# A change to a kernel

A Trainium2 kernel in raw Bass. Each change is traced through the code before it is run; then its result is given, and at the end why.

## The inputs

From the reference program:

~~~python
kernel_name = 'mk_adaln_attn_ffn_d1_seqx_r4_95f5b3'
~~~

The reference program's inputs, by name, type and shape:

~~~text
x: float32 [64, 64, 256]
condB_deltat: float32 [64]
itok_B_0_2: int32 [64]
L0_cond_amplitudes: float32 [64]
L0_cond_frequencies: float32 [64]
L0_attn_W_qkv: float32 [768, 256]
L0_attn_W_o: float32 [256, 256]
L0_attn_log_gamma: float32 [16]
L0_cond2_W1: float32 [256, 64]
L0_cond2_b1: float32 [64]
L0_cond2_v: float32 [64]
L0_ffn_clip_x: float32 [1]
L0_ffn_clip_down: float32 [1]
L0_ffn_w_gate: float32 [704, 256]
L0_ffn_w_up: float32 [704, 256]
L0_ffn_w_down: float32 [256, 704]
~~~

## The kernel

This version passes the check below. Parts that the changes do not touch are left out, as marked.

~~~python
from contextlib import ExitStack
import numpy as np
import concourse.bass as bass
from concourse import mybir
ALU = mybir.AluOpType
ACT = mybir.ActivationFunctionType
AX = mybir.AxisListType
F32 = mybir.dt.float32
F32R = mybir.dt.float32r
BF16 = mybir.dt.bfloat16
I32 = mybir.dt.int32
I8 = mybir.dt.int8
P = 128
B, S, D = 64, 64, 256
NH, DK = 16, 16
NA = 64
NI = 704
TOK = B * S
DC = D // P
HC = NH // DC
QR = HC // 2
HW = D // 2
PP = 4
TG = PP * P
G = TOK // TG
NPAIR = TOK // P
IC = -(-NI // P)
LAST = IC - 1
IH = NI - LAST * P
TB = 1024
NB = TOK // TB
U = 2 * LAST + 1
V = LAST + 1
LENT = ((5,), (1, 4, 5), (1, 3, 4), (0, 2, 4))
ACT_ROWS = {(0, 2): 3, (0, 3): 4, (0, 5): 5, (1, 2): 6, (2, 0): 7}
POOL_ROWS = {(0, 3): 3, (0, 4): 4, (1, 1): 5, (1, 2): 6, (2, 1): 7}
POOL_WIDENS = (1, 3, 5)
QMAX = 127.0
LN_EPS = 1e-5
NEG = 1e30
TWO_PI = 2.0 * np.pi
PI_1 = 6.28125
PI_2 = float(np.float32(np.floor((TWO_PI - PI_1) * 2**20) / 2**20))
PI_3 = TWO_PI - PI_1 - PI_2
ROUND = 1.5 * 2.0**23
RSQRT_SEED = float(0x5F3759DF)
NEWTON = 3
def build(nc, x, x_t, row, kinds, cols, w_qkv_t, w_o_t, w_o, w1, w_gate, w_up, w_down, out):
    x_g = x.rearrange("b s d -> (b s) d").rearrange("(g p q) d -> g q p d", p=PP, q=P)
    out_u = out.rearrange("(c p) (n t) -> n p c t", p=P, t=512)
    xt_g = x_t.rearrange("(c p) (g t) -> g p c t", p=P, t=TG)
    cs_dram = nc.dram_tensor("cs_dram", [2, TOK], F32).ap()
    x1_dram = nc.dram_tensor("x1_dram", [D, TOK], F32).ap()
    x1_u = x1_dram.rearrange("(c p) (n t) -> n p c t", p=P, t=512)
    with ExitStack() as ctx:
        def sb(name, shape, dt=F32):
            return ctx.enter_context(nc.sbuf_tensor(name, shape, dt))
        def sem(name):
            return ctx.enter_context(nc.semaphore(name))
        psum = ctx.enter_context(nc.psum_tensor("psum", [P, 8 * 512], F32))
# ... lines 61 to 63 left out
        def carve(n):
            at[0] += n
            return arena[:, at[0] - n:at[0]]
# ... lines 67 to 87 left out
        def span(v):
            return 1024 if v < LAST else 512
        def hid_step(n, v):
            return arena[:, bass.ds(512 * (U * n + 2 * v), span(v))]
        hid_q = arena[:, :].bitcast(BF16).rearrange("p (n k) -> p n k", k=1024)
# ... lines 93 to 95 left out
        def raw(rows, cols, dt=F32):
            n = rows * cols * (1 if dt == I8 else 4) // 4
            at_raw[0] += n
            return pooled[:, at_raw[0] - n:at_raw[0]].bitcast(dt).rearrange("p (r d) -> p r d", r=rows)
# ... lines 100 to 155 left out
        d_amax = sb("d_amax", [P, 3, DC])
        gu_x = sb("gu_x", [P, 2, IC])
        q8 = sb("q8", [P, 2, DC * 512], I8)
        silu = sb("silu", [P, 4, 512])
# ... lines 160 to 191 left out
        rot_c, rot_left, rot_half, rot_done = sem("rot_chain"), sem("rot_left"), sem("rot_half"), sem("rot_done")
        xT_tr, xT_ok = sem("xT_tr"), sem("xT_ok")
        k_mm, kT_ok, q_mm, q_ok, pmask_ok = (sem(n) for n in ("k_mm", "kT_ok", "q_mm", "q_ok", "pmask_ok"))
        ksq_ok, var_mm, v_mm, v_ok = (sem(n) for n in ("ksq_ok", "var_mm", "v_mm", "v_ok"))
        attn_c, cond_c = sem("attn_chain"), sem("cond_chain")
        s_mm, dec_done, y_mm, yT_ok, o_mm, x1_done = (sem(n) for n in ("s_mm", "dec_done", "y_mm", "yT_ok", "o_mm", "x1_done"))
        x1T_tr, x1T0_ok, x1T1_ok, w1_mm, tanh_ok, sv_mm = (sem(n) for n in ("x1T_tr", "x1T0_ok", "x1T1_ok", "w1_mm", "tanh_ok", "sv_mm"))
        rs_ok, tables_ok = sem("rs_ok"), sem("tables_ok")
        ld_o_rows, w1o_mm, w1o_ok, gu_w_ok, y_act, y_dve = (sem(n) for n in ("ld_o_rows", "w1o_mm", "w1o_ok", "gu_w_ok", "y_act", "y_dve"))
        s_sub, ex_ok, p_ok, p_tr, pT_ok, pl_mm, pl_cp, pl_ok = (sem(n) for n in ("s_sub", "ex_ok", "p_ok", "p_tr", "pT_ok", "pl_mm", "pl_cp", "pl_ok"))
        gu_int, gu_tr, gu_ok, d_int, d_tr, dT_ok = (
            sem(n) for n in ("gu_int", "gu_tr", "gu_ok", "d_int", "d_tr", "dT_ok"))
        gate_w_ok, gx_ok = sem("gate_w_ok"), sem("gx_ok")
        xm_ok, xm_all, xs_ok = sem("xm_ok"), sem("xm_all"), sem("xs_ok")
        q8_ok, xq_ok, xq0_ok, g_mm, u_mm, silu_ok = (sem(n) for n in ("q8_ok", "xq_ok", "xq0_ok", "g_mm", "u_mm", "silu_ok"))
        up_ok, h_ok, hl_ok = sem("up_ok"), sem("h_ok"), sem("hl_ok")
        hm_done, hm_ok, hm_all, hs_ok = sem("hm_done"), sem("hm_ok"), sem("hm_all"), sem("hs_ok")
        scaled, fin_pool, hq_act = sem("scaled"), sem("fin_pool"), sem("hq_act")
        half_ok, xq1_ok = [sem(f"half_ok{i}") for i in range(2)], sem("xq1_ok")
        h8_act, h8_dve, hq_dve, hq_pool, d_mm, dc_ok, fin_ok, out_ok = (
            sem(n) for n in ("h8_act", "h8_dve", "hq_dve", "hq_pool", "d_mm", "dc_ok", "fin_ok", "out_ok"))
        x1_in_ok = [sem(f"x1_in_ok{u}") for u in range(2 * NB)]
        block = ctx.enter_context(nc.Block())
        SMALL = 16 * 2
        S_BANK = [4, 5, 6, 7]
        NS = DC * QR
        Y_BANK = [[bank[4], bank[5]], [bank[6], bank[7]]]
        K_BANK, Q_BANK, V_BANK = bank[0:2], bank[2:4], bank[0:2]
        scratch = bank[0].rearrange("q (i k) -> q i k", k=PP * NH)
        def o_bank(g, h):
            return bank[1 + h if g < G - 1 else 3 + 2 * h]
        def x1T_bank(c):
            return bank[2:4] if c < G - 1 else [bank[7], bank[6]]
        def pT_bank(c):
            return bank[2] if c < G - 2 else bank[4]
        def w1_bank(c):
            return bank[3] if c < G - 1 else bank[2]
        def sv_bank(c):
            return bank[2] if c < G - 1 else bank[4]
        def pool_bank(c):
            return bank[0:2]
        def last_pool_bank(k, b):
            return bank[2 + 2 * k + b][:, 0:TG // 2]
        def gu_bank(i, c):
            return bank[c if i else 6 + c][:, :].bitcast(BF16)
        def pool_rows(y, c):
            return y[:, :, TG * c:TG * c + TG].rearrange("q k (p b j) -> q b k p j", b=2, j=S)
        def y_psum(b, half):
            return Y_BANK[half][b][:, 0:D].rearrange("q (c n t) -> q c n t", c=DC, n=2)
        def y_part(y, b, half):
            return y[:, :, :].rearrange("q c (n b t) -> q b c n t", n=PP, b=2)[:, b, :, 2 * half:2 * half + 2, :]
        def gate_bank(v):
            return psum[:, 2048 * (v % 2):2048 * (v % 2) + span(v)]
        def up_bank(v):
            return psum[:, 2048 * (v % 2) + 1024:2048 * (v % 2) + 1024 + span(v)]
        def is_lent(n, v):
            return v in LENT[n]
        def own(n, v):
            return sum(not is_lent(m, w) for m in range(n + 1) for w in range(V if m < n else v)) + 1
        def lent(n, v):
            return sum(is_lent(m, w) for m in range(n + 1) for w in range(V if m < n else v)) + 1
        def made(engine, n, v):
            if is_lent(n, v):
                engine.wait_ge(hl_ok, lent(n, v))
            else:
                engine.wait_ge(h_ok, own(n, v))
        def before(n, v, steps):
            return divmod(V * n + v - steps, V)
        def silu_tile(n, v):
            return silus[(V * n + v) % len(silus)][:, 0:span(v)]
        def up_tile(n, v):
            return ups[(lent(n, v) - 1) % len(ups)][:, 0:span(v)]
        def pool_widens(n, v):
            return v in POOL_WIDENS and (n > 0 or v > 1)
        def dve_squeezes(n, v):
            return v == (1 if n else 2)
        def squeezed_by_act(n, v):
            done = sum(not dve_squeezes(m, w) for m in range(n + 1) for w in range(V if m < n else v + 1))
            return done + (0 if n < NB - 1 or v < V - 2 else 1 if v == V - 2 else -1)
        def squeezed_by_dve(n, v):
            return 1 + sum(dve_squeezes(m, w) for m in range(n + 1) for w in range(V if m < n else v + 1))
        def wait_squeezed(engine, n, v):
            if dve_squeezes(n, v):
                engine.wait_ge(h8_dve, squeezed_by_dve(n, v))
            else:
                engine.wait_ge(h8_act, squeezed_by_act(n, v))
        def widened_by_pool(n, v):
            return sum(pool_widens(m, w) for m in range(n + 1) for w in range(V if m < n else v + 1))
        def widened_by_dve(n, v):
            return 1 + sum(not pool_widens(m, w) for m in range(n + 1) for w in range(V if m < n else v + 1))
        def wait_widened(engine, n, v):
            if pool_widens(n, v):
                engine.wait_ge(hq_pool, widened_by_pool(n, v))
            else:
                engine.wait_ge(hq_dve, widened_by_dve(n, v))
# ... lines 287 to 306 left out
            def rows(g):
                sp.wait_ge(rot_done, g)
                sp.dma_start(xinT, xt_g[g]).then_inc(xin_in, 16)
            def cosines(g):
                for k in range(2):
                    sp.dma_start(cs_rows[:, k, :], cs_dram[k, bass.ds(TG * g, TG)].partition_broadcast(P)).then_inc(cs_in, 16)
            def residuals(g):
                sp.wait_ge(x1_done, 2 * g)
                sp.dma_start(xres[:, :, :], x_g[g]).then_inc(xres_in, 16)
            def store_x1(c):
                sp.wait_ge(x1T0_ok, c + 1)
                sp.wait_ge(x1T1_ok, c + 1)
                sp.dma_start(x1_u[c], x1T[:, :, :]).then_inc(x1_out, 16)
# ... lines 320 to 341 left out
            def last_out(u, c):
                sp.dma_start(out_u[u][:, c:c + 1, :], pooledT[:, c:c + 1, 512 * u:512 * u + 512]).then_inc(out_ok, 16)
# ... lines 344 to 357 left out
        def _(pool):
            count = [0]
            def link(ins):
                count[0] += 1
                ins.then_inc(pool_c, 1)
                pool.wait_ge(pool_c, count[0])
# ... lines 364 to 403 left out
            def low_x(g):
                for k in range(DC):
                    pool.wait_ge(xT_ok, DC * g + k + 1)
                    pool.tensor_tensor(xT_lo[:, k, :], xrotT[:, k, :], xT[:, k, :].bitcast(F32), ALU.subtract).then_inc(xl_ok, 1)
            def allowed(c):
                def by_kind(k):
                    return kind[:, k, PP * c:PP * c + PP].unsqueeze(2).to_broadcast([P, PP, S])
                def cols(k):
                    return base[:, k, :].unsqueeze(1).to_broadcast([P, PP, S])
# ... lines 413 to 440 left out
            def widen_rows(i, k):
                pool.wait_ge(q8_ok, i)
                pool.tensor_copy(xq[:, :, 512 * i:512 * i + 512], q8[:, k, :].rearrange("p (c t) -> p c t", c=DC)).then_inc(xq_ok, 1)
            for n in range(NB):
                for v in range(V):
# ... lines 446 to 451 left out
                    if is_lent(n, v):
                        pool.wait_ge(up_ok, lent(n, v))
                        pool.tensor_tensor(hid_step(n, v), up_tile(n, v), silu_tile(n, v), ALU.mult).then_inc(hl_ok, 1)
            for n in range(NB):
                for v in range(V):
# ... lines 457 to 465 left out
        def _(act):
# ... lines 467 to 471 left out
            act.wait_ge(lg_abs, 2)
            act.activation(lg[:, 2, :], lg[:, 1, :], ACT.Exp, scale=-1.0).then_inc(lg_exp, 1)
            count = [0]
            def link(ins):
                count[0] += 1
                ins.then_inc(act_c, 1)
                act.wait_ge(act_c, count[0])
            def integers(raw, ints_8, ints, inv, signal):
                for r in range(raw.shape[1]):
                    ins = act.activation(ints_8[:, r, :], raw[:, r, :], ACT.Identity, scale=inv[:, r:r + 1])
                link(ins)
                act.activation(ints, ints_8, ACT.Copy).then_inc(signal, 1)
            def gate_weights_last():
                act.wait_ge(gu_tr, 2)
                act.activation(gT[0][:, 1, :], gu_bank(0, 1)[:, 0:NI], ACT.Copy).then_inc(gate_w_ok, 1)
            def down_weights(part):
                act.wait_ge(d_tr, 1)
                if part == 0:
                    act.activation(dT[:, 0:4, :], bank[0][:, :].bitcast(BF16), ACT.Copy).then_inc(dT_ok, 1)
                    return
                last_rows = bank[1][:, :].bitcast(BF16)
                act.activation(dT[:, 4, :], last_rows[:, 0:D], ACT.Copy).then_inc(dT_ok, 1)
                for b in range(2):
                    half = slice(IH * b, IH * b + IH)
                    act.activation(dT[half, LAST, :], last_rows[half, D:2 * D], ACT.Copy).then_inc(dT_ok, 1)
            def k_copies(g, k):
                act.wait_ge(k_mm, DC * g + k + 1)
                act.activation(ksq[:, k, :], K_BANK[k][:, :], ACT.Square).then_inc(ksq_ok, 1)
                act.activation(kT[:, k, :], K_BANK[k][:, :], ACT.Copy).then_inc(kT_ok, 1)
            def q_copies(g, c):
                act.wait_ge(q_mm, DC * g + c + 1)
                for odd in range(2):
                    act.activation(qblk[:, c, odd, :], Q_BANK[c][:, :], ACT.Identity, scale=pmask[:, odd:odd + 1]).then_inc(q_ok, 1)
            def y_copy(g, half):
                act.wait_ge(y_mm, 2 * g + half + 1)
                if g == G - 1:
                    act.activation(y_part(y_all, 0, half), y_psum(0, half), ACT.Copy).then_inc(y_act, 1)
                for b in range(2):
                    if g == G - 1 and b == 1:
                        act.wait_ge(y_dve, half + 1)
                    act.activation(y_part(yT, b, half), y_psum(b, half), ACT.Copy).then_inc(yT_ok, 1)
            def next_x(g):
                act.wait_ge(rot_done, g + 1)
                act.wait_ge(v_mm, 2 * g)
                for k in range(DC):
                    act.activation(xT[:, k, :], xrotT[:, k, :], ACT.Copy).then_inc(xT_ok, 1)
            def x1_columns(c, k):
                act.wait_ge(x1T_tr, DC * c + k + 1)
                act.wait_ge(x1_out, 16 * c)
                act.activation(x1T[:, k, :], x1T_bank(c)[k][:, :], ACT.Copy).then_inc((x1T0_ok, x1T1_ok)[k], 1)
            def weights_t(c):
                act.wait_ge(p_tr, c + 1)
                act.activation(pT[:, :, :].rearrange("p q j -> p (q j)"), pT_bank(c)[:, 0:PP * S], ACT.Copy).then_inc(pT_ok, 1)
            def hidden_tanh(c):
                act.wait_ge(w1_mm, c + 1)
                act.activation(tanhT, w1_bank(c)[:, 0:TG // 2], ACT.Tanh, bias=b1_col[:, 0:1]).then_inc(tanh_ok, 1)
            def exponents(c):
                act.wait_ge(s_sub, c + 1)
                act.activation(ex[:, :, :], sm[:, :, :], ACT.Exp).then_inc(ex_ok, 1)
            def pooled_rows(c):
                act.wait_ge(pl_mm, c + 1)
                for b in range(2):
                    if c == G - 2:
                        act.wait_ge(pl_ok, G - 2 + b + 1)
                    act.activation(pool_rows(pooledT, c)[:, b], pool_bank(c)[b].rearrange("q (k p j) -> q k p j", k=DC, j=S),
                                   ACT.Copy).then_inc(pl_cp, 1)
            def last_pooled_rows():
                for k in range(DC):
                    for b in range(2):
                        act.wait_ge(pl_ok, G + 2 * k + b + 1)
                        act.activation(pool_rows(pooledT, G - 1)[:, b, k], last_pool_bank(k, b).rearrange("q (p j) -> q p j", j=S),
                                       ACT.Copy).then_inc(pl_cp, 1)
# ... lines 544 to 570 left out
            for g in range(G):
                c = g - 1
                if g + 1 < G and g:
                    next_x(g + 1)
                if g:
                    x1_columns(c, 0)
                    x1_columns(c, 1)
                if g >= 2 and g < G:
                    weights_t(c - 1)
                if g:
# ... lines 581 to 588 left out
                if g == 0:
                    next_x(1)
                if g + 1 < G and g != 1:
                    k_copies(g + 1, 0)
                    if g:
# ... lines 594 to 608 left out
                if g == 1:
                    act.activation(clip_s[:, 0, :], clip, ACT.Exp, scale=-1.0).then_inc(lg_exp, 1)
                    act.wait_ge(d_sc_ok, 1)
                    integers(raw_d, d_8, d_ints[:, :, :], d_amax[:, 1, :], d_int)
# ... lines 613 to 619 left out
            pooled_rows(G - 2)
            act.activation(table[:, :], f_col[:, :], ACT.Silu)
            gate_weights_last()
            last_pooled_rows()
            def round_rows(i, k):
                if i == 2:
                    act.wait_ge(xq0_ok, DC)
                elif i == 3:
                    act.wait_ge(xq1_ok, 1)
                elif i > 3:
                    act.wait_ge(xq_ok, i - 3)
                act.activation(q8[:, k, :].rearrange("p (c t) -> p c t", c=DC), pooledT[:, :, 512 * i:512 * i + 512],
                               ACT.Identity, scale=x_sc[:, 4:5]).then_inc(q8_ok, 1)
            act.wait_ge(xs_ok, 1)
            act.activation(half_0[:, 1, :], pooledT[:, 1, 0:512], ACT.Identity, scale=x_sc[:, 4:5]).then_inc(half_ok[1], 1)
            round_rows(1, 1)
            round_rows(2, 0)
            act.wait_ge(gx_ok, 1)
            for n in range(NB):
                for v in range(V):
                    act.wait_ge(g_mm, V * n + v + 1)
                    if V * n + v >= len(silus):
                        made(act, *before(n, v, len(silus)))
                    act.activation(silu_tile(n, v), gate_bank(v), ACT.Silu, scale=gu_x[:, 0, v:v + 1]).then_inc(silu_ok, 1)
                    if is_lent(n, v):
                        act.wait_ge(u_mm, V * n + v + 1)
                        if lent(n, v) > len(ups):
                            act.wait_ge(hl_ok, lent(n, v) - len(ups))
                        act.activation(up_tile(n, v), up_bank(v), ACT.Copy).then_inc(up_ok, 1)
                    if (n, v) in ACT_ROWS:
                        round_rows(ACT_ROWS[n, v], ACT_ROWS[n, v] % 2)
            act.wait_ge(hs_ok, 1)
            act.activation(h8[:, 1, :], hid[:, 1, :], ACT.Identity, scale=k_col[:, 0:1]).then_inc(h8_act, 1)
            for n in range(NB):
                for v in range(V) if n < NB - 1 else (0, 1, 2, 3, LAST, V - 2):
                    if dve_squeezes(n, v) or n == 0 and v == 0:
                        continue
                    if n:
                        wait_widened(act, n - 1, v)
                    act.activation(h8_flat[:, 1024 * v:1024 * v + span(v)], hid_step(n, v), ACT.Identity,
                                   scale=k_col[:, v:v + 1]).then_inc(h8_act, 1)
            wait_squeezed(act, NB - 1, V - 2)
            act.activation(hid_q[:, U * NB - 3:U * NB - 1, 0:512], h8[:, 2 * V - 4:2 * V - 2, :], ACT.Copy).then_inc(hq_act, 1)
            act.wait_ge(dc_ok, 1)
            act.wait_ge(d_mm, 4 * (NB - 1))
            act.activation(silu_3[:, 0:512], bank[4 * ((NB - 2) % 2) + 3][:, :], ACT.Identity, scale=d_col[:, 1:2]).then_inc(scaled, 1)
        @block.tensor
        def _(pe):
            pe.wait_ge(consts, 1)
            def parts(o, n, hi, lo, w_hi, w_lo, low_ready, signal, stationary_w):
                def mm(w, x, k, start=False, stop=False):
                    return pe.matmul(o, w(k), x(k), start=start, stop=stop) if stationary_w else pe.matmul(o, x(k), w(k), start=start, stop=stop)
                for k in range(n):
                    mm(w_hi, hi, k, start=(k == 0))
                    mm(w_lo, hi, k)
                low_ready()
                for k in range(n):
                    last = mm(w_hi, lo, k, stop=(k == n - 1))
                if signal is not None:
                    last.then_inc(signal, 1)
            def scores(g, c):
                pe.wait_ge(kT_ok, DC * g + c + 1)
                pe.wait_ge(q_ok, 2 * DC * g + 2 * c + 2)
                if g == 0 and c == 0:
                    pe.wait_ge(xl_ok, DC)
                    pe.wait_ge(csr_ok, 2)
                    pe.wait_ge(csT_ok, 1)
                for p in range(PP):
                    for b in range(2):
                        t = p * P + b * S
                        for r in range(QR):
                            if c == 1 and p == 0 and b == 0:
                                pe.wait_ge(dec_done, NS * g + r + 1)
                            rows = slice(32 * r, 32 * r + 32)
                            mm = pe.matmul(bank[S_BANK[r]][S * b:S * b + S, p * P:p * P + P], kT[rows, c, t:t + S], qblk[rows, c, :, t:t + S],
                                           start=True, stop=True)
                            if p == PP - 1 and b == 1:
                                mm.then_inc(s_mm, 1)
            def values(g, half, i, c):
                if i == 0 and c == 0:
                    pe.wait_ge(v_ok, PP * g + (2 * half + 2 if g else PP))
                    pe.wait_ge(dec_done, NS * g + NS)
                p = 2 * half + i
                at_y = (c * 2 + i) * S
                for odd in range(2):
                    for b in range(2):
                        rows = slice(S * b, S * b + S)
                        for r in range(QR):
                            at_v = (c * QR + r) * 64 + odd * 32
                            last = pe.matmul(Y_BANK[half][b][32 * r:32 * r + 32, at_y:at_y + S], vpad[rows, p, at_v:at_v + 32],
                                             dec[rows, c, r, p, odd * S:odd * S + S], start=(odd == 0), stop=(odd == 1))
                if i == 1 and c == DC - 1:
                    last.then_inc(y_mm, 1)
            def project(g, p):
                pe.wait_ge(yT_ok, 4 * g + 2 * (p // 2) + 2)
                if p == 0 and g < G - 1:
                    pe.wait_ge(kT_ok, DC * (g + 1) + DC)
                if p == 2 and g < G - 1:
                    pe.wait_ge(q_ok, 2 * DC * (g + 1) + 2)
                tokens = slice(p * P, p * P + P)
                parts(o_bank(g, p // 2)[:, (p % 2) * D:(p % 2) * D + D], DC, lambda c: yT[:, c, tokens], lambda c: yT_lo[:, c, tokens],
                      lambda c: woT[:, c, :], lambda c: woT_lo[:, c, :], lambda: pe.wait_ge(yl_ok, 4 * g + 2 * (p // 2) + 2), o_mm if p % 2 else None, False)
            def pool_tokens(c):
                pe.wait_ge(pT_ok, c + 1)
                def mm(k, p, b):
                    rows = slice(S * b, S * b + S)
                    at_p = k * TG // 2 + p * S
                    o = pool_bank(c)[b][:, at_p:at_p + S] if c < G - 1 else last_pool_bank(k, b)[:, p * S:p * S + S]
                    return pe.matmul(o, x1[c % 2][rows, p, k * P:k * P + P],
                                     pT[rows, p // 2, (p % 2) * S:(p % 2) * S + S], start=True, stop=True)
                for k in range(DC):
                    for p in range(PP):
                        for b in range(2):
                            last = mm(k, p, b)
                    if c == G - 1 or k == DC - 1:
                        last.then_inc(pl_mm, 1)
            def x1_rows(c):
# ... lines 737 to 742 left out
                for k in range(DC):
                    if c == G - 1 and k:
                        pe.wait_ge(xs_ok, 1)
                    for p in range(PP):
                        last = pe.transpose(x1T_bank(c)[k][:, p * P:p * P + P], x1[c % 2][:, p, k * P:k * P + P], ident[:, :])
                    last.then_inc(x1T_tr, 1)
            def weights_turn(c):
                pe.wait_ge(p_ok, c + 1)
                if c < G - 2:
                    pe.wait_ge(x1T0_ok, c + 2)
                elif c == G - 2:
                    pe.wait_ge(yl_ok, 4 * (G - 1) + 2)
                else:
                    pe.wait_ge(s_sub, G)
                for q in range(2):
                    last = pe.transpose(pT_bank(c)[:, q * P:q * P + P], pn[:, q, :], ident[:, :])
                last.then_inc(p_tr, 1)
            def hidden_layer(c):
                pe.wait_ge(ld_small, SMALL)
                pe.wait_ge(x1T0_ok, c + 1)
                pe.wait_ge(x1T1_ok, c + 1)
                for k in range(DC):
                    for h in range(2):
                        last = pe.matmul(w1_bank(c)[NA * h:NA * h + NA, 0:TG // 2], w1_sb[:, k, :], x1T[:, k, TG // 2 * h:TG // 2 * (h + 1)],
                                         start=(k == 0), stop=(k == DC - 1))
                last.then_inc(w1_mm, 1)
            def hidden_weights():
                pe.wait_ge(ld_o_rows, 16)
                pe.wait_ge(ld_small, SMALL)
                for e in range(DC):
                    for k in range(DC):
                        last = pe.matmul(bank[2][:, e * NA:e * NA + NA], raw_o_rows[:, k, e * P:e * P + P], w1_sb[:, k, :],
                                         start=(k == 0), stop=(k == DC - 1))
                last.then_inc(w1o_mm, 1)
            def halves(k, w, tokens_of, start=False, stop=False):
                for h in range(2):
                    last = pe.matmul(w1_bank(G - 1)[NA * h:NA * h + NA, 0:TG // 2], w, tokens_of[:, k, TG // 2 * h:TG // 2 * (h + 1)],
                                     start=start, stop=stop)
                return last
            def hidden_of_x():
                pe.wait_ge(s_sub, G - 1)
                pe.wait_ge(xin_in, 16 * (G - 1))
                for k in range(DC):
                    halves(k, w1_sb[:, k, :], xinT, start=(k == 0))
            def hidden_of_y():
                pe.wait_ge(y_act, 2)
                pe.wait_ge(y_dve, 2)
                for k in range(DC):
                    last = halves(k, w1o[:, k * NA:k * NA + NA], y_all, stop=(k == DC - 1))
                last.then_inc(w1_mm, 1)
            def score_rows(c):
                pe.wait_ge(v_rep_ok, 2)
                pe.wait_ge(tanh_ok, c + 1)
                if c == G - 1:
                    pe.wait_ge(pT_ok, G - 1)
                for q in range(2):
                    for e in range(2):
                        last = pe.matmul(sv_bank(c)[S * e:S * e + S, q * P:q * P + P], v_rep[:, q, :],
                                         tanhT[:, e * P:e * P + P], start=True, stop=True)
                last.then_inc(sv_mm, 1)
            def keep_clock(times, o, w, rows):
                for _ in range(times):
                    pe.matmul(o, w[:, :], rows, start=True, stop=True)
            def gate_up_weights(i, c):
                o = gu_bank(i, c)
                for k in range(IC):
                    n = P if k < LAST else IH
                    last = pe.transpose(o[:, k * P:k * P + n], gu_ints[i][0:n, k, c * P:c * P + P], identb[0:n, 0:n])
                last.then_inc(gu_tr, 1)
            def down_weights(first):
                for k in range(first, first + 2):
                    n = P if k < LAST else IH
                    o = bank[0 if k < 4 else 1][:, :].bitcast(BF16)
                    for c in range(DC):
                        a = (k % 4) * D + c * P
                        last = pe.transpose(o[0:n, a:a + P], d_ints[:, c, k * P:k * P + n], identb[:, :])
                        if k == LAST:
                            last = pe.transpose(o[IH:2 * IH, a:a + P], d_ints[:, c, k * P:k * P + n], identb[:, :])
                if first + 2 == IC:
                    last.then_inc(d_tr, 1)
            def project_x(g, o, s, j, signal):
                cols = slice(j * P, j * P + P)
                parts(o[j][:, :], DC, lambda k: xT[:, k, :], lambda k: xT_lo[:, k, :], lambda k: wT[:, s, k, cols],
                      lambda k: wT_lo[:, s, k, cols], lambda: pe.wait_ge(xl_ok, DC * g + DC), signal, True)
# ... lines 827 to 837 left out
            def squares(g, k, half=None):
                if half != 1:
                    pe.wait_ge(ksq_ok, DC * g + k + 1)
                    if k == 0:
                        pe.wait_ge(kT_ok, DC * g + 1)
                for p in range(PP) if half is None else range(2 * half, 2 * half + 2):
                    last = pe.matmul(scratch[:, 0, p * NH + k * HC:p * NH + k * HC + HC], ksq[:, k, p * P:p * P + P], hmask[:, :],
                                     start=True, stop=True)
                if k == DC - 1 and half != 0:
                    last.then_inc(var_mm, 1)
            def project_v(g):
# ... lines 849 to 852 left out
                for j in (0, 1) if g else (1, 0):
                    if g == 0 and j == 0:
                        pe.wait_ge(rs_ok, 1)
                    for p in range(2 * j, 2 * j + 2):
# ... lines 857 to 885 left out
            for g in range(G):
                c = g - 1
                def project_whole(o, s, j, signal):
                    project_half(g + 1, o, s, j, 0, signal)
                    project_half(g + 1, o, s, j, 1, signal)
# ... lines 891 to 916 left out
                    def values_pair(half, i):
                        values(g, half, i, 0)
                        values(g, half, i, 1)
# ... lines 920 to 943 left out
                else:
                    for half in range(2):
                        for i in range(2):
                            for k in range(DC):
                                values(g, half, i, k)
                            if half == 0 and i == 0:
                                pe.wait_ge(d_int, 1)
                                pe.wait_ge(pl_cp, 2 * c)
                            if half == 0 or i == 0:
                                down_weights(2 * (2 * half + i))
                            if half == 0 and i == 1:
                                hidden_of_x()
                    project(g, 0)
# ... lines 957 to 973 left out
            def every_row(o, col, ready, done):
                pe.wait_ge(ready, 1)
                pe.transpose(o[:, 0:P], col.to_broadcast([P, P]), ident[:, :]).then_inc(done, 1)
            every_row(bank[6], x_sc[:, 0:1], xm_ok, xm_all)
            x1_rows(G - 1)
            keep_clock(2, bank[0], identb, gT[0][:, 0, 0:512])
            def first_products():
                def mm(i, c, half):
                    o = gate_bank(0) if i == 0 else up_bank(0)
                    return pe.matmul(o[:, 512 * half:512 * half + 512], gT[i][:, c, 0:P], xq[:, c, 512 * half:512 * half + 512],
                                     start=(c == 0), stop=(c == DC - 1))
                pe.wait_ge(gate_w_ok, 1)
                pe.wait_ge(gu_w_ok, 2)
                pe.wait_ge(xq0_ok, 1)
                mm(0, 0, 0)
                pe.wait_ge(pl_cp, 2 * (G - 1) + 2)
                mm(1, 0, 0)
                pe.wait_ge(xq0_ok, 2)
                mm(0, 1, 0)
                pe.wait_ge(gu_w_ok, 3)
                mm(1, 1, 0)
                pe.wait_ge(xq1_ok, 1)
                mm(0, 0, 1)
                mm(0, 1, 1).then_inc(g_mm, 1)
                mm(1, 0, 1)
                mm(1, 1, 1).then_inc(u_mm, 1)
                pe.wait_ge(pl_cp, 2 * (G - 1) + 4)
            def products(n):
                for v in range(V):
                    if n == 0 and v == 0:
                        first_products()
                        continue
                    for i, done in ((0, g_mm), (1, u_mm)):
                        o = gate_bank(v) if i == 0 else up_bank(v)
                        if v == 0 and i == 0:
                            pe.wait_ge(xq_ok, 2 * n - 1)
                        if n == 0 and v == 1 and i == 1:
                            pe.wait_ge(x1T0_ok, G)
                            pe.wait_ge(x1T1_ok, G)
                        if V * n + v >= 2:
                            m, w = before(n, v, 2)
                            if i == 0:
                                pe.wait_ge(silu_ok, V * m + w + 1)
                            elif is_lent(m, w):
                                pe.wait_ge(up_ok, lent(m, w))
                            else:
                                pe.wait_ge(h_ok, own(m, w))
                        if v < LAST:
                            for half in range(2):
                                if v == 0 and i == 0 and half == 1:
                                    pe.wait_ge(xq_ok, 2 * n)
                                for c in range(DC):
                                    mm = pe.matmul(o[:, 512 * half:512 * half + 512], gT[i][:, c, v * P:v * P + P],
                                                   xq[:, c, TB * n + 512 * half:TB * n + 512 * half + 512], start=(c == 0), stop=(c == DC - 1))
                        else:
                            for c in range(DC):
                                for b in range(2):
                                    mm = pe.matmul(o[IH * b:IH * b + IH, :], gT[i][:, c, LAST * P:NI],
                                                   xq[:, c, TB * n + 512 * b:TB * n + 512 * b + 512], start=(c == 0), stop=(c == DC - 1))
                        mm.then_inc(done, 1)
            for n in range(NB):
                products(n)
            def down(n):
                for v in range(V):
                    if n or v:
                        wait_widened(pe, n, v)
                    if v == LAST:
# ... lines 1041 to 1044 left out
                    for half in range(2):
                        if n == 0 and v == 0:
                            pe.wait_ge(hq_dve, half + 1)
                        for c in range(DC):
                            if v == 0 and n >= 2:
                                pe.wait_ge(fin_ok, 4 * (n - 2) + 2 * half + c + 1)
                            wide_down(n, v, half, c)
            def wide_down(n, v, half, c):
                return pe.matmul(bank[4 * (n % 2) + 2 * half + c][:, :], dT[:, v, c * P:c * P + P], hid_q[:, U * n + 2 * v + half, 0:512],
                                 start=(v == 0), stop=(n == NB - 1 and v == V - 2))
            def narrow_down(n, half, c):
                rows = slice(IH * half, IH * half + IH)
                return pe.matmul(bank[4 * (n % 2) + 2 * half + c][:, :], dT[rows, LAST, c * P:c * P + P],
                                 hid_q[rows, U * n + U - 1, 0:512], start=False, stop=(n < NB - 1))
            def last_down(n):
# ... lines 1060 to 1063 left out
                            if v == 0:
                                pe.wait_ge(fin_ok, 4 * (n - 2) + 2 * half + c + 1)
                            wide_down(n, v, half, c)
                wait_widened(pe, n, LAST)
                for c in range(DC):
                    for half in range(2):
                        narrow_down(n, half, c)
                for half in range(2):
                    for c in range(DC):
                        for v in (2, 3, 4):
                            if half == 0 and c == 0:
                                if v == V - 2:
                                    pe.wait_ge(hq_act, 1)
                                else:
                                    wait_widened(pe, n, v)
                            mm = wide_down(n, v, half, c)
                        mm.then_inc(d_mm, 1)
            keep_clock(22, bank[7], identb, gT[0][:, 0, 0:512])
            pe.wait_ge(h_ok, own(NB - 1, V - 1))
            pe.wait_ge(up_ok, lent(NB - 1, LENT[NB - 1][-1]))
            pe.wait_ge(silu_ok, V * NB)
            pe.wait_ge(dT_ok, 4)
            every_row(bank[6], h_sc[:, 0:1], hm_ok, hm_all)
            keep_clock(8, bank[7], identb, gT[0][:, 0, 0:512])
            for n in range(NB - 1):
                down(n)
            last_down(NB - 1)
        @block.vector
        def _(dve):
            count = [0]
            def link(ins):
                count[0] += 1
                ins.then_inc(dve_c, 1)
                dve.wait_ge(dve_c, count[0])
            dve.memset(v_rep[:, :, :], 0.0).then_inc(dve_c, 1)
            count[0] += 1
            dve.memset(vpad, 0.0).then_inc(zeros, 1)
# ... lines 1101 to 1155 left out
            def low_weights(i, w, hi, lo):
                dve.wait_ge(w_ok, i + 1)
                dve.tensor_tensor(lo, w, hi.bitcast(F32), ALU.subtract).then_inc(wl_ok, 1)
# ... lines 1159 to 1170 left out
            def gu_weights(i, c):
                dve.wait_ge(gu_tr, (1, 2, 3, 4)[2 * i + c])
                dve.tensor_copy(gT[i][:, c, :], gu_bank(i, c)[:, 0:NI]).then_inc(gu_w_ok, 1)
            def scales(raw, amax, inv, signal):
                link(dve.tensor_reduce(amax, raw, AX.X, ALU.max, apply_absolute_value=True))
                link(dve.tensor_scalar(amax, amax, 1.0 / QMAX, None, ALU.mult))
                dve.reciprocal(inv, amax).then_inc(signal, 1)
            def gu_scales(i):
                dve.wait_ge(ld_gu[i], 16 * 3)
                scales(raw_gu[i], g_sc[:, i, :], g_inv[:, i, :], g_sc_ok[i])
            def down_scales():
                dve.wait_ge(ld_d, 16)
                scales(raw_d, d_amax[:, 0, :], d_amax[:, 1, :], d_sc_ok)
            def decays(g, c):
                for r in range(QR):
                    dve.wait_ge(s_mm, NS * g + QR * c + r + 1)
                    h = c * HC + 2 * r
                    two_heads = decay[:, h:h + 2, :].rearrange("p h t -> p (h t)").unsqueeze(1).to_broadcast([P, PP, P])
                    dve.tensor_tensor(dec[:, c, r, :, :], bank[S_BANK[r]].rearrange("q (n k) -> q n k", n=PP), two_heads,
                                      ALU.mult).then_inc(dec_done, 1)
            def residual(g, h):
                dve.wait_ge(o_mm, 2 * g + h + 1)
                if h == 0:
                    dve.wait_ge(xres_in, 16 * g + 16)
                two = slice(2 * h, 2 * h + 2)
                dve.tensor_tensor(x1[g % 2][:, two, :], o_bank(g, h).rearrange("q (p d) -> q p d", p=2), xres[:, two, :],
                                  ALU.add).then_inc(x1_done, 1)
            def low_y(g, half):
                if g == G - 1:
                    dve.wait_ge(y_mm, 2 * g + half + 1)
                    dve.tensor_copy(y_part(y_all, 1, half), y_psum(1, half)).then_inc(y_dve, 1)
                for b in range(2):
                    dve.wait_ge(yT_ok, 4 * g + 2 * half + b + 1)
                    dve.tensor_tensor(y_part(yT_lo, b, half), y_psum(b, half), y_part(yT, b, half).bitcast(F32), ALU.subtract).then_inc(yl_ok, 1)
# ... lines 1205 to 1220 left out
            def pooling_setup():
                for h in range(2):
                    rows = slice(NA * h, NA * h + NA)
                    dve.tensor_scalar(v_rep[rows, h, :], ones[rows, 0:S], v_col[rows, 0:1], None, ALU.mult).then_inc(v_rep_ok, 1)
                dve.tensor_copy(identb[:, :], ident[:, :]).then_inc(dve_c, 1)
                count[0] += 1
            N_LINKS = 2 + 3 * NEWTON
            C_LINKS = 5
            def newton(g):
                done = [0]
                def step(ins):
                    done[0] += 1
                    ins.then_inc(attn_c, 1)
                    dve.wait_ge(attn_c, N_LINKS * g + done[0])
# ... lines 1235 to 1248 left out
            def scale_v(g, p):
                dve.wait_ge(rs_ok, g + 1)
                dve.wait_ge(v_mm, 2 * g + (p // 2 + 1 if g else 2 - p // 2))
                rows = V_BANK[p // 2][:, (p % 2) * D:(p % 2) * D + D].rearrange("q (n o d) -> q n o d", o=2, d=DK)
                slots = vpad[:, p, :].rearrange("q (n s d) -> q n s d", s=4, d=DK)[:, :, 0:4:3, :]
                norm = rs[:, p * NH:p * NH + NH].rearrange("q (n o) -> q n o", o=2).unsqueeze(3).to_broadcast([P, NH // 2, 2, DK])
                dve.tensor_tensor(slots, rows, norm, ALU.mult).then_inc(v_ok, 1)
            def cstep(c, i, ins):
                ins.then_inc(cond_c, 1)
                dve.wait_ge(cond_c, C_LINKS * c + i)
            def softmax_scores(c):
                dve.wait_ge(sv_mm, c + 1)
                dve.wait_ge(masks_on, c + 1)
                cstep(c, 1, dve.tensor_tensor(sm[:, :, :], sv_bank(c)[:, 0:PP * S].rearrange("p (n l) -> p n l", l=S), mask, ALU.add))
                cstep(c, 2, dve.tensor_reduce(sm_c[:, 0, :], sm[:, :, :], AX.X, ALU.max))
                dve.tensor_tensor(sm[:, :, :], sm[:, :, :], sm_c[:, 0, :].unsqueeze(2).to_broadcast([P, PP, S]),
                                  ALU.subtract).then_inc(s_sub, 1)
            def softmax_weights(c):
                dve.wait_ge(ex_ok, c + 1)
                cstep(c, 3, dve.tensor_reduce(sm_c[:, 1, :], ex[:, :, :], AX.X, ALU.add))
                cstep(c, 4, dve.tensor_tensor(sm_c[:, 2, :], sm_c[:, 1, :], cnt[:, PP * c:PP * c + PP], ALU.mult))
                cstep(c, 5, dve.reciprocal(sm_c[:, 3, :], sm_c[:, 2, :]))
                if c:
                    dve.wait_ge(p_tr, c)
                dve.tensor_tensor(pn[:, :, :].rearrange("p q (b l) -> p (q b) l", l=S), ex[:, :, :],
                                  sm_c[:, 3, :].unsqueeze(2).to_broadcast([P, PP, S]), ALU.mult).then_inc(p_ok, 1)
            def largest_rows(c):
                dve.wait_ge(pl_cp, 2 * c + 2)
                dve.tensor_reduce(p_max[:, c:c + 1], pooledT[:, :, TG * c:TG * c + TG], AX.XY, ALU.max,
                                  apply_absolute_value=True).then_inc(pl_ok, 1)
# ... lines 1279 to 1282 left out
            for g in range(G):
# ... lines 1284 to 1297 left out
                if g:
                    softmax_scores(c)
                if g >= 2 and g < G - 1:
                    largest_rows(c - 1)
                if g == G - 1:
# ... lines 1303 to 1345 left out
            dve.reciprocal(x_sc[:, 4:5], x_sc[:, 3:4]).then_inc(xs_ok, 1)
            dve.wait_ge(xs_ok, 1)
            dve.tensor_scalar(half_0[:, 0, :], pooledT[:, 0, 0:512], x_sc[:, 4:5], None, ALU.mult).then_inc(half_ok[0], 1)
            dve.wait_ge(half_ok[0], 1)
            dve.tensor_copy(xq[:, 0, 0:512], half_0[:, 0, :]).then_inc(xq0_ok, 1)
            gu_weights(1, 1)
            dve.wait_ge(half_ok[1], 1)
            dve.tensor_copy(xq[:, 1, 0:512], half_0[:, 1, :]).then_inc(xq0_ok, 1)
            dve.tensor_scalar(gu_x[:, :, :], g_sc[:, :, :], x_sc[:, 3:4], None, ALU.mult).then_inc(gx_ok, 1)
            dve.wait_ge(q8_ok, 1)
            dve.tensor_copy(xq[:, :, 512:1024], q8[:, 1, :].rearrange("p (c t) -> p c t", c=DC)).then_inc(xq1_ok, 1)
            for k in range(DC):
                dve.wait_ge(x1T_tr, DC * c + k + 1)
                dve.wait_ge(x1_out, 16 * c)
                dve.tensor_copy(x1T[:, k, :], x1T_bank(c)[k][:, :]).then_inc((x1T0_ok, x1T1_ok)[k], 1)
            def product(n, v):
                dve.wait_ge(silu_ok, V * n + v + 1)
                dve.wait_ge(u_mm, V * n + v + 1)
                dve.tensor_tensor(hid_step(n, v), up_bank(v), silu_tile(n, v), ALU.mult).then_inc(h_ok, 1)
            def largest(n, v):
                made(dve, n, v)
                dve.tensor_reduce(h_max[:, n, v:v + 1], hid_step(n, v), AX.X, ALU.max, apply_absolute_value=True).then_inc(hm_done, 1)
            product(0, 0)
            product(0, 1)
            product(0, 2)
            largest(0, 0)
            product(0, 3)
            product(0, 4)
            largest(0, 4)
            largest(0, 2)
            dve.wait_ge(x1_out, 16 * G)
            product(1, 0)
            largest(0, 5)
            largest(0, 3)
            product(1, 2)
            largest(1, 1)
            product(1, 3)
            largest(1, 2)
            largest(1, 3)
            largest(1, 0)
            product(2, 0)
            largest(2, 0)
            largest(1, 4)
            product(2, 2)
            largest(0, 1)
            largest(2, 1)
            largest(1, 5)
            largest(2, 2)
            product(2, 5)
            largest(2, 3)
            largest(2, 4)
            product(3, 1)
            largest(3, 0)
            largest(3, 1)
            product(3, 3)
            largest(2, 5)
            largest(3, 2)
            largest(3, 3)
            product(3, 5)
            largest(3, 5)
            largest(3, 4)
            dve.wait_ge(hm_done, NB * V)
            link(dve.tensor_tensor(h_max[:, :, :], h_max[:, :, :], gu_x[:, 1, :].unsqueeze(1).to_broadcast([P, NB, V]), ALU.mult))
            dve.tensor_reduce(h_sc[:, 0:1], h_max[:, :, :].rearrange("p n v -> p (n v)"), AX.X, ALU.max).then_inc(hm_ok, 1)
            dve.wait_ge(hm_all, 1)
            link(dve.tensor_reduce(h_sc[:, 1:2], bank[6][:, 0:P], AX.X, ALU.max))
            link(dve.tensor_tensor(h_sc[:, 3:4], h_sc[:, 1:2], clip_s[:, 2, 1:2], ALU.mult))
            link(dve.reciprocal(h_sc[:, 4:5], h_sc[:, 3:4]))
            dve.tensor_scalar(k_col[:, :], gu_x[:, 1, :], h_sc[:, 4:5], None, ALU.mult).then_inc(hs_ok, 1)
            dve.wait_ge(hs_ok, 1)
            def squeeze(n, v):
                if n:
                    wait_widened(dve, n - 1, v)
                dve.tensor_scalar(h8_flat[:, 1024 * v:1024 * v + span(v)], hid_step(n, v), k_col[:, v:v + 1], None, ALU.mult).then_inc(h8_dve, 1)
            def widen(n, v):
                m = span(v) // 512
                wait_squeezed(dve, n, v)
                dve.tensor_copy(hid_q[:, U * n + 2 * v:U * n + 2 * v + m, 0:512], h8[:, 2 * v:2 * v + m, :]).then_inc(hq_dve, 1)
            def finish(n, i):
                half, c = i // DC, i % DC
                tile = pooledT[:, c, 1024 * n + 512 * half:1024 * n + 512 * half + 512]
                dve.wait_ge(d_mm, 4 * n + (i if n == NB - 1 else DC * c + half) + 1)
                dve.wait_ge(x1_in_ok[2 * n + half], 16)
                dve.scalar_tensor_tensor(tile, bank[4 * (n % 2) + i][:, :], d_col[:, c:c + 1], tile, ALU.mult, ALU.add).then_inc(fin_ok, 1)
# ... lines 1430 to 1464 left out
_INS = {"x": "x", "x_t": "x", "kinds": "itok_B_0_2", "w_qkv_t": "L0_attn_W_qkv", "w_o_t": "L0_attn_W_o", "w_o": "L0_attn_W_o", "w1": "L0_cond2_W1",
        "w_gate": "L0_ffn_w_gate", "w_up": "L0_ffn_w_up", "w_down": "L0_ffn_w_down"}
_ROW = ("condB_deltat", "L0_attn_log_gamma", "L0_ffn_clip_x", "L0_ffn_clip_down")
_COLS = ("L0_cond_frequencies", "L0_cond_amplitudes", "L0_cond2_b1", "L0_cond2_v")
def kernel(**inputs):
# ... lines 1470 to 1475 left out
    laid = {"row": _np.concatenate([_np.asarray(inputs[n]).reshape(-1) for n in _ROW]),
            "cols": _np.stack([_np.tile(_np.asarray(inputs[n]).reshape(-1), 2) for n in _COLS], axis=1)}
    for arg, name in [*_INS.items(), ("row", None), ("cols", None)]:
# ... lines 1479 to 1481 left out
        args[arg] = nc.dram_tensor(f"in_{arg}", a.shape, _mybir.dt.from_np(a.dtype), kind="ExternalInput").ap()
    args["out"] = nc.dram_tensor("out_0", (D, TOK), F32, kind="ExternalOutput").ap()
# ... lines 1484 to 1487 left out
~~~

## The check

Each version is built for the chip and then run in the instruction-level simulator with its race detector on. The run must end, and the outputs must be finite and agree with the reference within bounds. A version can fail by a data race, a semaphore race, a deadlock, NaN or inf, wrong values, a read of memory that it has not written, or a refusal by the build. The simulator fills memory that was never written with NaN and refuses most reads of bytes that still belong to an earlier tile.

## Change 1, to the kernel above

~~~diff
--- before.py
+++ after.py
@@ -31,9 +31,9 @@
 NB = TOK // TB
 U = 2 * LAST + 1
 V = LAST + 1
-LENT = ((5,), (1, 4, 5), (1, 3, 4), (0, 2, 4))
-ACT_ROWS = {(0, 2): 3, (0, 3): 4, (0, 5): 5, (1, 2): 6, (2, 0): 7}
-POOL_ROWS = {(0, 3): 3, (0, 4): 4, (1, 1): 5, (1, 2): 6, (2, 1): 7}
+LENT = ((4,), (2, 5), (0, 1, 3, 4, 5), (1, 3, 5))
+ACT_ROWS = {(0, 0): 3, (0, 1): 4, (0, 3): 5, (1, 0): 6, (1, 4): 7}
+POOL_ROWS = {(0, 0): 3, (0, 3): 4, (0, 5): 5, (1, 1): 6, (1, 4): 7}
 POOL_WIDENS = (1, 3, 5)
 QMAX = 127.0
 LN_EPS = 1e-5
@@ -207,6 +207,7 @@
         up_ok, h_ok, hl_ok = sem("up_ok"), sem("h_ok"), sem("hl_ok")
         hm_done, hm_ok, hm_all, hs_ok = sem("hm_done"), sem("hm_ok"), sem("hm_all"), sem("hs_ok")
         scaled, fin_pool, hq_act = sem("scaled"), sem("fin_pool"), sem("hq_act")
+        g_half, u_half, silu_half, h_half = (sem(n) for n in ("g_half", "u_half", "silu_half", "h_half"))
         half_ok, xq1_ok = [sem(f"half_ok{i}") for i in range(2)], sem("xq1_ok")
         h8_act, h8_dve, hq_dve, hq_pool, d_mm, dc_ok, fin_ok, out_ok = (
             sem(n) for n in ("h8_act", "h8_dve", "hq_dve", "hq_pool", "d_mm", "dc_ok", "fin_ok", "out_ok"))
@@ -637,10 +638,15 @@
             act.wait_ge(gx_ok, 1)
             for n in range(NB):
                 for v in range(V):
+                    a = 0
+                    if n == 0 and v == 0:
+                        a = 512
+                        act.wait_ge(g_half, 1)
+                        act.activation(silu_tile(0, 0)[:, 0:a], gate_bank(0)[:, 0:a], ACT.Silu, scale=gu_x[:, 0, 0:1]).then_inc(silu_half, 1)
                     act.wait_ge(g_mm, V * n + v + 1)
                     if V * n + v >= len(silus):
                         made(act, *before(n, v, len(silus)))
-                    act.activation(silu_tile(n, v), gate_bank(v), ACT.Silu, scale=gu_x[:, 0, v:v + 1]).then_inc(silu_ok, 1)
+                    act.activation(silu_tile(n, v)[:, a:], gate_bank(v)[:, a:], ACT.Silu, scale=gu_x[:, 0, v:v + 1]).then_inc(silu_ok, 1)
                     if is_lent(n, v):
                         act.wait_ge(u_mm, V * n + v + 1)
                         if lent(n, v) > len(ups):
@@ -989,9 +995,9 @@
                 pe.wait_ge(pl_cp, 2 * (G - 1) + 2)
                 mm(1, 0, 0)
                 pe.wait_ge(xq0_ok, 2)
-                mm(0, 1, 0)
+                mm(0, 1, 0).then_inc(g_half, 1)
                 pe.wait_ge(gu_w_ok, 3)
-                mm(1, 1, 0)
+                mm(1, 1, 0).then_inc(u_half, 1)
                 pe.wait_ge(xq1_ok, 1)
                 mm(0, 0, 1)
                 mm(0, 1, 1).then_inc(g_mm, 1)
@@ -1079,7 +1085,7 @@
                             mm = wide_down(n, v, half, c)
                         mm.then_inc(d_mm, 1)
             keep_clock(22, bank[7], identb, gT[0][:, 0, 0:512])
-            pe.wait_ge(h_ok, own(NB - 1, V - 1))
+            pe.wait_ge(h_ok, own(NB - 1, V - 2))
             pe.wait_ge(up_ok, lent(NB - 1, LENT[NB - 1][-1]))
             pe.wait_ge(silu_ok, V * NB)
             pe.wait_ge(dT_ok, 4)
@@ -1361,49 +1367,56 @@
             def product(n, v):
                 dve.wait_ge(silu_ok, V * n + v + 1)
                 dve.wait_ge(u_mm, V * n + v + 1)
-                dve.tensor_tensor(hid_step(n, v), up_bank(v), silu_tile(n, v), ALU.mult).then_inc(h_ok, 1)
+                a = 0 if n or v else 512
+                dve.tensor_tensor(hid_step(n, v)[:, a:], up_bank(v)[:, a:], silu_tile(n, v)[:, a:], ALU.mult).then_inc(h_ok, 1)
+            def first_half():
+                dve.wait_ge(silu_half, 1)
+                dve.wait_ge(u_half, 1)
+                dve.tensor_tensor(hid_step(0, 0)[:, 0:512], up_bank(0)[:, 0:512], silu_tile(0, 0)[:, 0:512], ALU.mult).then_inc(h_half, 1)
             def largest(n, v):
                 made(dve, n, v)
+                if n == 0 and v == 0:
+                    dve.wait_ge(h_half, 1)
                 dve.tensor_reduce(h_max[:, n, v:v + 1], hid_step(n, v), AX.X, ALU.max, apply_absolute_value=True).then_inc(hm_done, 1)
+            first_half()
             product(0, 0)
             product(0, 1)
+            largest(0, 0)
             product(0, 2)
-            largest(0, 0)
             product(0, 3)
-            product(0, 4)
-            largest(0, 4)
+            largest(0, 3)
             largest(0, 2)
+            product(0, 5)
             dve.wait_ge(x1_out, 16 * G)
             product(1, 0)
+            largest(1, 0)
+            product(1, 1)
+            largest(0, 4)
+            largest(0, 1)
+            product(1, 3)
             largest(0, 5)
-            largest(0, 3)
-            product(1, 2)
+            product(1, 4)
+            largest(1, 3)
             largest(1, 1)
-            product(1, 3)
             largest(1, 2)
-            largest(1, 3)
-            largest(1, 0)
-            product(2, 0)
+            largest(1, 4)
+            largest(1, 5)
+            product(2, 2)
+            largest(2, 2)
+            largest(2, 1)
             largest(2, 0)
-            largest(1, 4)
-            product(2, 2)
-            largest(0, 1)
-            largest(2, 1)
-            largest(1, 5)
-            largest(2, 2)
-            product(2, 5)
             largest(2, 3)
+            product(3, 0)
             largest(2, 4)
-            product(3, 1)
             largest(3, 0)
+            largest(2, 5)
+            product(3, 2)
             largest(3, 1)
-            product(3, 3)
-            largest(2, 5)
             largest(3, 2)
+            product(3, 4)
             largest(3, 3)
-            product(3, 5)
+            largest(3, 4)
             largest(3, 5)
-            largest(3, 4)
             dve.wait_ge(hm_done, NB * V)
             link(dve.tensor_tensor(h_max[:, :, :], h_max[:, :, :], gu_x[:, 1, :].unsqueeze(1).to_broadcast([P, NB, V]), ALU.mult))
             dve.tensor_reduce(h_sc[:, 0:1], h_max[:, :, :].rearrange("p n v -> p (n v)"), AX.X, ALU.max).then_inc(hm_ok, 1)
~~~

### Trace

**Step 1, the hunks.**
- Constants: `LENT`, `ACT_ROWS` and `POOL_ROWS` change, which moves who multiplies each hidden step and when `q8` rows are rounded and widened.
- Four semaphores are added: `g_half, u_half, silu_half, h_half`.
- ACT: the Silu of step (0,0) is split at column 512.
- PE: `mm(0, 1, 0)` and `mm(1, 1, 0)` gain increments.
- PE tail: the wait becomes `own(NB - 1, V - 2)`.
- DVE: `product(0,0)` is split, `first_half` added, `largest(0,0)` gains a wait, and the product/largest list is reordered.

**Step 2, constants and coverage.** IC = 6, LAST = 5, V = 6, U = 11, NB = 4, IH = 64. The unlent steps are n=0: 0,1,2,3,5; n=1: 0,1,3,4; n=2: 2; n=3: 0,2,4. That makes 13, and 11 are lent. The DVE list has products 00, 01, 02, 03, 05, 10, 11, 13, 14, 22, 30, 32, 34: the same 13, in `own` order, so `h_ok` counts match. The `largest` calls cover 0..5 once for each n, 24 in all, so `hm_done` reaches `NB * V` = 24.

**Step 3, the PE tail.** Does `own(3, 4)` name a reachable value? Unlent steps before (3,4): 5+4+1+2 = 12, plus 1 gives 13. The old argument (3,5) would give 14, which no increment reaches, since 5 is now lent. `lent(3, LENT[3][-1])` = lent(3,5) = 1+2+5+2+1 = 11, which ACT reaches. `every_row(bank[6], ...)` overwrites the up bank of (3,5), which is bank 6, after `up_ok` 11. Before those waits `keep_clock(22, bank[7], ...)` writes bank 7, last used by up (3,3). The up product of (3,5) already waited for (3,3) by `pe.wait_ge(up_ok, lent(m, w))`, so bank 7 has been read. Banks 0 to 3 are free by `silu_ok` 24 and `h_ok` 13.

**Step 4, the split of step (0,0) on PE and ACT.** Gate (0,0) uses banks 0 and 1, up uses 2 and 3. `mm(0,1,0)` has c = 1, so it closes the bank 0 group and `g_half` = 1 means that group has finished. ACT then reads bank 0 only, while PE goes on to banks 2, 1 and 3. The Trainium skill states that collisions are per bank and quadrant, so no bank is shared. `u_half` likewise closes bank 2, and DVE reads it while PE writes 1 and 3, then 4 to 7.

Is the Silu scale ready? `act.wait_ge(gx_ok, 1)` stands before the loop. The second part takes columns 512 to 1023 after `g_mm` 1. For every other step a = 0, the whole tile. Each matmul still carries at most one increment of its own.

**Step 5, reuse after the split.** Gate bank 0 is rewritten at (0,2) after `silu_ok` 1, set by the second Silu, which follows the first in ACT's FIFO. Up bank 0 is rewritten after `h_ok` 1 from the second product, and `first_half` precedes it on DVE. The skill calls ACT and DVE strict FIFO, so the later completion covers the earlier read. Reuse of the silu slot goes by the same `h_ok` 1 through `made`.

The first 512 columns of `hid_step(0,0)` are read by `largest(0,0)`, which waits both `h_ok` 1 and `h_half` 1. Either wait supplies the same-engine completion wait that the skill says a DVE read after write needs, since product (0,0) follows `first_half` on DVE. Later squeezes come behind `hs_ok`, which follows all 24 maxima.

**Step 6, earlier writes into shared memory.** Could the halves land on bytes still used? `g_half` comes after PE waited `xq0_ok` 2, so both reads of `half_0` are done. `first_half` follows the `xq1_ok` copy and both x1T copies on DVE. The carving of the arena is left out, so the alias of columns 0 to 511 is not visible. Step (0,5), columns 5120 to 5631, is now written by DVE before `dve.wait_ge(x1_out, 16 * G)`, where Pool wrote it earlier. Whether Pool had a wait of its own there is left out; the passing DVE wait stood in front of the n = 1 writes. No overlap is shown.

**Step 7, the q8 rows.** Slot is i % 2. ACT rounds row 3 at (0,0) after `xq1_ok` 1, which DVE sets before any product. Row 4 at (0,1) waits `xq_ok` 1, row 5 at (0,3) waits 2, row 6 at (1,0) waits 3, row 7 at (1,4) waits 4. Pool widens row 3 at (0,0), 4 at (0,3), 5 at (0,5), 6 at (1,1), 7 at (1,4), each behind `q8_ok` i.

Row 2 is not in `POOL_ROWS`, yet PE needs `xq_ok` 6, so its widening lies in left-out lines of the Pool loop. If it goes before row 3, the counts 1 to 6 stand for rows 2 to 7 and row i waits for row i-2, its own slot. If it came after (0,0), `xq_ok` 1 would mean row 3, and row 4 could overwrite row 2. Nothing printed places it there; this remains a risk.

PE needs counts 1,2 for n=1, 3,4 for n=2, 5,6 for n=3. All are issued by Pool no later than (1,4).

**Step 8, a cycle?** With s = 6n + v, PE at s needs the Silu of s-2 and the up consumption of s-2; ACT at s needs an earlier step made. A lent `largest` therefore waits only for own products with smaller s.
- First trips: `largest(0,4)` comes after product (1,1); Pool's (0,4) needs rows 3 and 4 and `up_ok` 1.
- Middle: `largest(1,2)` and `(1,5)` come after product (1,4). Pool's (1,2) follows row 6, rounded at ACT (1,0). Pool's (1,5) follows row 7, rounded at (1,4), which needs row 5, widened at Pool (0,5). `largest(2,1)`, `(2,0)`, `(2,3)` come after product (2,2).
- Last: `(2,4)` after (3,0), `(3,1)` after (3,2), `(3,3)` and `(3,5)` after (3,4).

Up copies wait `hl_ok, lent - len(ups)`, which is always an earlier Pool product. The lengths of `silus` and `ups` are left out, but every wait goes backward for any positive length. PE's (0,1) up waits for `x1T0_ok` and `x1T1_ok` G, set before `first_half` on DVE. No cycle closes.

**Step 9, operands.** `[:, a:]` on tiles of width 1024 or 512 with a = 0, or 512 on (0,0) only, never gives an empty width. DVE takes one PSUM input and one SBUF input, and all operands start at partition 0. Pool's new lent steps read `up_tile`, which is SBUF. Four single-increment semaphores each have one producer.

**Step 10, forecast.** Counts, orders and the tail all follow the new tables. The riskiest new access is the early `first_half` write with its read in `largest(0,0)`, closed by `dve.wait_ge(h_half, 1)`. The remaining doubts are the unseen placing of row 2 and the unseen arena aliases, either of which would be a data race. A pass is expected.

Verdict before the run: it passes the check (chance of passing: 83 in 100).

### Result

The version passed the check. It also gave the right result on a Trainium2 chip.

## Why change 1 passed

A near version deadlocked:

~~~text
DeadlockException: Deadlock detected!
simulate(): machine quiescent with 40 timeline(s) still parked — deadlock:
  core 0 I-154: parked on SemWait { wait: SyncWait { sync_type: semaphore, id: 236, ant_name: Some("fin_ok"), wait_mode: sem_ge_imm, wait_value: Some(2), wait_reg: None }, receive_overhead_ns: 0 }
  core 0 I-4181: parked on SemWait { wait: SyncWait { sync_type: semaphore, id: 214, ant_name: Some("h_ok"), wait_mode: sem_ge_imm, wait_value: Some(14), wait_reg: None }, receive_overhead_ns: 12 }
[cut]
~~~

From that version to this one:

~~~diff
--- before.py
+++ after.py
@@ -1086,5 +1086,5 @@
                         mm.then_inc(d_mm, 1)
             keep_clock(22, bank[7], identb, gT[0][:, 0, 0:512])
-            pe.wait_ge(h_ok, own(NB - 1, V - 1))
+            pe.wait_ge(h_ok, own(NB - 1, V - 2))
             pe.wait_ge(up_ok, lent(NB - 1, LENT[NB - 1][-1]))
             pe.wait_ge(silu_ok, V * NB)
~~~

The most fragile place is the PE tail wait `pe.wait_ge(h_ok, own(NB - 1, V - 2))`. `own(n, v)` counts the unlent steps before (n, v) and adds one, so it names that step's own DVE product only when (n, v) is itself unlent. The new `LENT` leaves 5+4+1+3 = 13 unlent steps, and only DVE's 13 `product` calls raise `h_ok`. (3,5) is now lent: `own(3, 5)` is 14, which no instruction can reach. `own(3, 4)` is 13, the last product. In the unchanged kernel (3,5) was unlent, there were 14 products, and `own(NB - 1, V - 1)` was 14.

The near version kept `V - 1`. Its message shows I-4181 parked on `h_ok` with wait value 14. The message names no engine, but no other printed wait asks for 14: `made` and the `products` waits never ask for more than 13. PE therefore never reaches `every_row(bank[6], h_sc[:, 0:1], hm_ok, hm_all)` or the down projection. DVE then stays at `dve.wait_ge(hm_all, 1)` and does not come to `finish`, so the `fin_ok` wait for 2 is a follower; its own line is likely among those left out.

The rule is in the code: a `wait_ge` value must not exceed the semaphore's total increments. The other new accesses of the split hold through `silu_half` and `h_half`, and through `g_half` and `u_half`, these two each raised on the matmul that closes its bank's group.

The trace in hindsight. The forecast was right. Step 3 decided it: it counted 12+1 = 13 for `own(3, 4)`, found 14 unreachable, and `lent(3, 5)` = 1+2+5+2+1 = 11 reachable. Steps 4 and 5 close the half split on printed lines.

Two doubts rested on left-out lines. Step 7 could not place the widening of row 2; step 6 could not see arena aliases under the early (0,5) write. The simulator pass shows that neither gave a race or wrong values in that run, and the chip run gave the right result; the placing itself stays unprinted. Step 8 did not know the lengths of `silus` and `ups`, but its argument from earlier steps did not need them.

To carry over. When a change moves steps between engines that count on separate semaphores, recompute every final wait whose value is derived from a step, check that the named step still belongs to that engine, and compare the value with the total increments.
